# A change to a kernel

A Trainium2 kernel in raw Bass. Each change is traced through the code before it is run; then its result is given, and at the end why.

## The inputs

The reference program's inputs, by name, type and shape:

~~~text
x: float32 [32, 256, 64]
adj: float32 [256, 256]
L0_gnn_weight: float32 [320, 64]
L0_gnn_bias: float32 [64]
L1_gnn_Wh: float32 [8, 64, 128]
L1_gnn_bh: float32 [8, 128]
L1_gnn_W_out: float32 [1024, 64]
L1_gnn_b_out: float32 [64]
~~~

## The kernel

This version passes the check below. Parts that the changes do not touch are left out, as marked.

~~~python
import concourse.bass as bass
from concourse import mybir
from contextlib import ExitStack
P = 128
NEG_INF = 1e16
SLOPE = 0.01
EPS = 1e-5
MIX = "mix"
SLOTS = [0, 1, 2, 3, 4, 5, MIX, 6, 7]
LAG = dict(y=0, y_hi=0, y_lo=0, scores=0, values=1, weighted=1, mask=1, masked=2, shifted=1, transposed=2,
           exp=2, applied=3, reciprocal=3, normalised=3, part_hi=4, part_lo=3, back=4, back_sb=5,
           projected=5, biased=5, leaky=6, out_hi=6, out_lo=5, out=6)
def graph_block(nc, x, adj, l0_w, l0_b, wh, bh, w_out, b_out, out):
    F32 = mybir.dt.float32
    F32R = mybir.dt.float32r
    ALU = mybir.AluOpType
    ACT = mybir.ActivationFunctionType
    AX = mybir.AxisListType
    B, N, K = x.shape
    HEADS, _, D = wh.shape
    T = N // P
    NM = l0_w.shape[0] // K
    CB = 8
    CHUNKS = B // CB
    PAIRS = CB // 2
    BK = CB * K
    ctx = ExitStack()
    with ctx:
        def sb(name, shape, dt=F32):
            return ctx.enter_context(nc.sbuf_tensor(name, shape, dt))
        def sem(name):
            return ctx.enter_context(nc.semaphore(name))
        bank = [ctx.enter_context(nc.psum_tensor(f"bank{i}", [P, 512], F32)) for i in range(8)]
        ident = sb("ident", [P, P])
# ... lines 35 to 42 left out
        head_wt = sb("head_wt", [D, HEADS, 2, K])
        head_b_rows = sb("head_b_rows", [HEADS, D])
        head_b = sb("head_b", [D, HEADS])
        head_hi = sb("head_hi", [P, HEADS, D], F32R)
        head_lo = sb("head_lo", [P, HEADS, D], F32R)
        gram = sb("gram", [P, HEADS, P], F32R)
        out_w = sb("out_w", [P, HEADS, K])
        out_parts = sb("out_parts", [P, HEADS, 2, K], F32R)
        out_b = sb("out_b", [P, K])
# ... lines 52 to 76 left out
        pz = sb("pz", [P, 3, T, K])
        y = sb("y", [P, 2, N], F32R)
        pz_parts = sb("pz_parts", [P, 2, T, 2, K], F32R)
        pzt = sb("pzt", [P, 2, N], F32R)
        cat_raw = sb("cat_raw", [D, 2, N])
        cat = sb("cat", [D, 2, N])
        cat_hi = sb("cat_hi", [D, 2, N], F32R)
        cat_lo = sb("cat_lo", [D, 2, N], F32R)
        m_parts = sb("m_parts", [K, 2, N])
        m_ht = sb("m_ht", [K, N])
        m_hv = sb("m_hv", [P, T, K + 1])
        m_o = sb("m_o", [P, T, K])
        m_l = sb("m_l", [P, T, K])
        Y, HV, SC, ST, AV, CT, WO, ZT = bank
# ... lines 91 to 115 left out
        s_wt_sb = sem("head_weights_t_in_sbuf")
        s_w_hi = sem("head_weights_high")
        s_w_lo = sem("head_weights_low")
        s_gram = sem("gram_done")
        s_gram_hi = sem("gram_high")
        s_gram_lo = sem("gram_low")
# ... lines 122 to 128 left out
        a_av = sem("applied")
        a_rs = sem("reciprocal")
        a_pz = sem("normalised")
        h_y = sem("head_y_done")
        h_y_hi = sem("head_y_high")
        h_y_lo = sem("head_y_low")
        h_pz_hi = sem("head_normalised_high")
        h_pz_lo = sem("head_normalised_low")
        h_zt = sem("head_normalised_transposed")
        h_zt_sb = sem("head_normalised_t_in_sbuf")
        h_ct = sem("head_projected")
        h_cat = sem("head_projected_with_bias")
        h_lk = sem("head_leaky")
        h_cat_hi = sem("head_leaky_high")
        h_cat_lo = sem("head_leaky_low")
        h_wo = sem("head_projected_out")
        m_read = sem("mix_projection_read_out")
        m_ht_sb = sem("mix_ht_in_sbuf")
        m_tr = sem("mix_values_transposed")
        m_hv_sb = sem("mix_values_in_sbuf")
        m_bias = sem("mix_output_with_bias")
# ... lines 150 to 152 left out
        s_apart = sem("apart")
        MIX_AT = SLOTS.index(MIX)
        class Slot:
# ... lines 156 to 169 left out
            def at_or_later(self, n):
                return type(self.g) is not int or self.n >= n
            def after(self, heads):
                return type(self.g) is not int or self.heads > heads
            def head_before(self, k):
                at = self.at
                while k:
                    at -= 1
                    if SLOTS[at] != MIX:
                        k -= 1
                return slot_at(self.r, at)
        def slot_at(b, at):
            while at < 0:
                at += len(SLOTS)
                b = b - 1
            return Slot(b, at)
        def at_stage(b, p, stage):
            s = slot_at(b, p - LAG[stage])
            return s if s.exists else None
        def head_at(b, p, stage):
            s = at_stage(b, p, stage)
            return None if s is None or s.is_mix else s
        def mix_at(b, p, stage):
            s = at_stage(b, p, stage)
            return s if s is not None and s.is_mix else None
        def last_in_tile(b, p, stage):
            for back in (3, 6):
                s = slot_at(b, p - LAG[stage] - back)
                if s.exists:
                    return s
        def rounds(engine, body):
            body(0)
            body(1)
            with nc.Fori(2, B, engines=[engine]) as b:
                body(b)
            body(B)
            body(B + 1)
        def apart(eng):
            eng.sem_inc(s_apart, 1)
        block = ctx.enter_context(nc.Block())
        @block.sync
        def _(sp):
            xv = x.rearrange("b (p t) k -> p b (t k)", t=T)
            xd = xs[:, :, :, :].rearrange("p b t k -> p b (t k)")
            sp.dma_start(adj_raw[:, :, :], adj.rearrange("(p t) m -> p t m", t=T)).then_inc(s_ld_adj, 16)
            for c in range(CHUNKS):
                sp.dma_start(xd[:, c * CB:(c + 1) * CB, :], xv[:, c * CB:(c + 1) * CB, :]).then_inc(s_ld_x[c], 16)
            ov = out.rearrange("b (p t) k -> p b (t k)", t=T)
            def store(g):
                sp.wait_ge(m_y, g + 1)
                sp.dma_start(ov[:, bass.ds(g, 1), :], xd[:, bass.ds(g, 1), :]).then_inc(s_out, 16)
            with nc.Fori(0, B, engines=[mybir.EngineType.SP]) as g:
                store(g)
            sp.wait_ge(s_out, 16 * B)
        @block.gpsimd
        def _(pool):
# ... lines 226 to 251 left out
            def shift(b, p):
                s = at_stage(b, p, "shifted")
                if s is None:
                    return
                pool.wait_ge(a_nv, s.n)
                apart(pool)
                for t in range(T):
                    here = nv[:, s.at % 3, t, :]
                    last = pool.tensor_scalar(here, here, -1.0, nmax[:, s.at % 3, t:t + 1], ALU.mult, ALU.add)
                last.then_inc(a_dd, 1)
            def product_low(b, p):
                s = at_stage(b, p, "part_lo")
                if s is None:
                    return
                if s.is_mix:
                    pool.wait_ge(a_pz, s.n)
                    apart(pool)
                    pool.tensor_tensor(m_o[:, :, :], pz[:, s.at % 3, :, :],
                                       out_b[:, :].unsqueeze(1).broadcast_to([P, T, K]), ALU.add).then_inc(m_bias, 1)
                    return
                pool.wait_ge(h_pz_hi, s.heads)
                apart(pool)
                pool.tensor_tensor(pz_parts[:, s.kind % 2, :, 1, :], pz[:, s.at % 3, :, :],
                                   pz_parts[:, s.kind % 2, :, 0, :].bitcast(F32), ALU.subtract).then_inc(h_pz_lo, 1)
            def out_low(b, p):
                s = at_stage(b, p, "out_lo")
                if s is None:
                    return
                if s.is_mix:
                    pool.wait_ge(m_lk, s.mixes)
                    apart(pool)
                    here = xs[:, bass.ds(s.g, 1), :, :].rearrange("p b t k -> p (b t) k")
                    pool.tensor_tensor(here, m_l[:, :, :], here, ALU.add).then_inc(m_y, 1)
                    return
                pool.wait_ge(h_cat_hi, s.heads)
                if s.after(2):
                    pool.wait_ge(h_wo, s.heads - 2)
                apart(pool)
                pool.tensor_tensor(cat_lo[:, s.kind % 2, :], cat[:, s.kind % 2, :],
                                   cat_hi[:, s.kind % 2, :].bitcast(F32), ALU.subtract).then_inc(h_cat_lo, 1)
            def attend(b):
                for p in range(len(SLOTS)):
                    shift(b, p)
                    product_low(b, p)
                    out_low(b, p)
            rounds(mybir.EngineType.Pool, attend)
        @block.scalar
        def _(act):
            def ln_act(n):
                act.wait_ge(s_ln, 4 * n + 2)
                act.activation(sq[:, :, :, :], hn[:, n % 2, :, :, :], ACT.Square).then_inc(s_ln_sq, 1)
                act.wait_ge(s_ln, 4 * n + 3)
                act.activation(ln_std[:, :], ln_var[:, :], ACT.Sqrt, scale=1.0 / K, bias=eps[:, :]).then_inc(s_ln_std, 1)
            def adj_copy():
                act.wait_ge(s_adj_tp, 1)
                act.activation(adj_t[:, :, :].rearrange("p t n -> p (t n)"), bank[0][:, :], ACT.Copy).then_inc(s_adj_t, 1)
# ... lines 308 to 324 left out
            for c in range(CHUNKS):
                conv_act(c)
                if c + 2 < CHUNKS:
                    ln_act(c + 2)
            act.activation(head_hi[:, :, :], head_w[:, :, :], ACT.Copy).then_inc(s_w_hi, 1)
            act.activation(out_parts[:, :, 0, :], out_w[:, :, :], ACT.Copy).then_inc(s_w_hi, 1)
            act.wait_ge(s_wt, 1)
            for r in range(2):
                act.activation(head_wt[:, :, r, :], bank[0][:, :].rearrange("d (h k) -> d h k", h=HEADS),
                               ACT.Copy).then_inc(s_wt_sb, 1)
            act.activation(head_b[:, :], bank[1][:, 0:HEADS], ACT.Copy).then_inc(s_wt_sb, 1)
            for i in range(2):
                act.wait_ge(s_gram, i + 1)
                act.activation(gram[:, 4 * i:4 * i + 4, :].rearrange("p h k -> p (h k)"), bank[2 + i][:, :],
                               ACT.Copy).then_inc(s_gram_hi, 1)
            def doubled(c):
                act.wait_ge(s_hn, CHUNKS + T * (c + 1))
                if c >= 2:
                    act.wait_ge(s_xt, PAIRS * (c - 1))
                zc = z[:, c * CB:(c + 1) * CB, :, 0:K].rearrange("p b t k -> p t b k")
                for r in range(2):
                    act.activation(z_two[c % 2][:, :, :, r, :], zc, ACT.Copy).then_inc(s_two, 1)
# ... lines 347 to 350 left out
            for i in range(B // 2):
                act.wait_ge(s_xt, i + 1)
                act.activation(zt_hi[:, 2 * i:2 * i + 2, :].rearrange("k b n -> k (b n)"), bank[i % 2][:, :],
                               ACT.Copy).then_inc(s_xt_hi, 1)
                if i % PAIRS == PAIRS - 1 and i // PAIRS + 2 < CHUNKS:
                    ln_act(CHUNKS + i // PAIRS + 2)
                    doubled(i // PAIRS + 2)
            def y_high(b, p):
                s = at_stage(b, p, "y_hi")
                if s is None:
                    return
                if s.is_mix:
                    act.wait_ge(h_wo, (s.g + 1) * HEADS)
                    for r in range(2):
                        last = act.activation(m_parts[:, r, :], WO[r * K:(r + 1) * K, 0:N], ACT.Copy)
                    last.then_inc(m_read, 1)
                    return
                act.wait_ge(h_y, s.heads)
                if s.after(2):
                    act.wait_ge(a_sc, s.head_before(2).n)
                act.activation(y[:, s.kind % 2, :], Y[:, 0:N], ACT.Copy).then_inc(h_y_hi, 1)
            def values(b, p):
                s = mix_at(b, p, "values")
                if s is not None:
                    act.wait_ge(m_tr, s.mixes)
                    act.activation(m_hv[:, :, 0:K], HV[:, 0:T * K].rearrange("p (t k) -> p t k", t=T),
                                   ACT.Copy).then_inc(m_hv_sb, 1)
            def exponentials(b, p):
                s = at_stage(b, p, "exp")
                if s is None:
                    return
                act.wait_ge(a_st, s.n)
                before = last_in_tile(b, p, "exp")
                if before is not None:
                    act.wait_ge(a_av, before.n)
                act.activation(pt[:, s.at % 3, :, :].rearrange("p t n -> p (t n)"), ST[:, :], ACT.Exp).then_inc(a_pt, 1)
            def normalise(b, p):
                s = at_stage(b, p, "normalised")
                if s is None:
                    return
                act.wait_ge(a_rs, s.n)
                before = last_in_tile(b, p, "normalised")
                if before is not None:
                    act.wait_ge(m_bias if before.is_mix else h_pz_lo, before.mixes if before.is_mix else before.heads)
                for t in range(T):
                    last = act.activation(pz[:, s.at % 3, t, :], AV[:, t * (K + 1):t * (K + 1) + K], ACT.Copy,
                                          scale=rs[:, s.at % 3, t:t + 1])
                last.then_inc(a_pz, 1)
            def product_high(b, p):
                s = head_at(b, p, "part_hi")
                if s is None:
                    return
                act.wait_ge(a_pz, s.n)
                if s.after(2):
                    act.wait_ge(h_zt, s.heads - 2)
                act.activation(pz_parts[:, s.kind % 2, :, 0, :], pz[:, s.at % 3, :, :], ACT.Copy).then_inc(h_pz_hi, 1)
            def back_to_sbuf(b, p):
                s = head_at(b, p, "back_sb")
                if s is None:
                    return
                act.wait_ge(h_zt, s.heads)
                if s.after(2):
                    act.wait_ge(h_ct, s.heads - 2)
                act.activation(pzt[:, s.kind % 2, :], ZT[:, 0:N], ACT.Copy).then_inc(h_zt_sb, 1)
            def add_bias(b, p):
                s = head_at(b, p, "biased")
                if s is None:
                    return
                act.wait_ge(h_ct, s.heads)
                if s.after(2):
                    act.wait_ge(h_lk, s.heads - 2)
                act.activation(cat_raw[:, s.kind % 2, :], CT[:, 0:N], ACT.Identity, bias=head_b[:, s.kind:s.kind + 1])\
                   .then_inc(h_cat, 1)
            def out_high(b, p):
                s = head_at(b, p, "out_hi")
                if s is None:
                    return
                act.wait_ge(h_lk, s.heads)
                if s.after(2):
                    act.wait_ge(h_wo, s.heads - 2)
                act.activation(cat_hi[:, s.kind % 2, :], cat[:, s.kind % 2, :], ACT.Copy).then_inc(h_cat_hi, 1)
            def attend(b):
                for p in range(len(SLOTS)):
                    back_to_sbuf(b, p)
                    values(b, p)
                    product_high(b, p)
                    y_high(b, p)
                    out_high(b, p)
                    normalise(b, p)
                    exponentials(b, p)
                    add_bias(b, p)
            rounds(mybir.EngineType.Activation, attend)
        @block.vector
        def _(dve):
# ... lines 445 to 462 left out
                def wide(a):
                    return a[:, :].unsqueeze(2).broadcast_to([P, CB * T, K])
# ... lines 465 to 482 left out
            def first_norm(c):
                dve.wait_ge(s_ld_x[c], 16)
                if c >= 2:
                    dve.wait_ge(s_pt, 2 * (c - 1))
                layernorm(c, c)
            first_norm(0)
            first_norm(1)
            for c in range(CHUNKS):
                for t in range(T):
                    dve.wait_ge(s_cm, 3 * T * c + 2 * T + t + 1)
                    dve.wait_ge(s_xb, c + 1)
                    dve.tensor_tensor(xs[:, c * CB:(c + 1) * CB, t, :],
                                      bank[6 + t][:, :].rearrange("p (b k) -> p b k", b=CB),
                                      xb[:, c % 2, :, t, :], ALU.add).then_inc(s_x1, 1)
                if c + 2 < CHUNKS:
                    first_norm(c + 2)
            dve.wait_ge(s_w_hi, 2)
            dve.tensor_tensor(head_lo[:, :, :], head_w[:, :, :], head_hi[:, :, :].bitcast(F32), ALU.subtract).then_inc(s_w_lo, 1)
            dve.tensor_tensor(out_parts[:, :, 1, :], out_w[:, :, :], out_parts[:, :, 0, :].bitcast(F32), ALU.subtract).then_inc(s_w_lo, 1)
            for i in range(2):
                dve.wait_ge(s_gram_hi, i + 1)
                part = gram[K:P, 4 * i:4 * i + 4, :].rearrange("p h k -> p (h k)")
                dve.tensor_tensor(part, bank[2 + i][K:P, :], part.bitcast(F32), ALU.subtract).then_inc(s_gram_lo, 1)
            def low_parts(c):
                for i in range(c * PAIRS, (c + 1) * PAIRS):
                    dve.wait_ge(s_xt_hi, i + 1)
                    dve.tensor_tensor(zt_lo[:, 2 * i:2 * i + 2, :].rearrange("k b n -> k (b n)"), bank[i % 2][:, :],
                                      zt_hi[:, 2 * i:2 * i + 2, :].bitcast(F32).rearrange("k b n -> k (b n)"),
                                      ALU.subtract).then_inc(s_xt_lo, 1)
# ... lines 512 to 517 left out
            def weigh(b, p):
                s = at_stage(b, p, "weighted")
                if s is not None:
                    dve.wait_ge(a_sc, s.n)
                    dve.tensor_tensor(u[:, s.at % 3, :, :].rearrange("p t n -> p (t n)"), SC[:, :],
                                      neg_adj[:, :, :].rearrange("p t n -> p (t n)"), ALU.mult).then_inc(a_u, 1)
            def mask(b, p):
                s = at_stage(b, p, "mask")
                if s is not None:
                    dve.wait_ge(a_u, s.n)
                    if s.at_or_later(2):
                        dve.wait_ge(a_nv, s.n - 1)
                    dve.tensor_scalar(msk[:, :, :].rearrange("p t n -> p (t n)"),
                                      u[:, s.at % 3, :, :].rearrange("p t n -> p (t n)"), 0.0, NEG_INF,
                                      ALU.is_equal, ALU.mult).then_inc(a_msk, 1)
            def masked(b, p):
                s = at_stage(b, p, "masked")
                if s is None:
                    return
                dve.wait_ge(a_msk, s.n)
                before = last_in_tile(b, p, "masked")
                if before is not None:
                    dve.wait_ge(a_st, before.n)
                apart(dve)
                for t in range(T):
                    last = dve.tensor_tensor_reduce(nv[:, s.at % 3, t, :], msk[:, t, :], u[:, s.at % 3, t, :], 1.0, 3e38,
                                                    ALU.add, ALU.min, nmax[:, s.at % 3, t:t + 1])
                last.then_inc(a_nv, 1)
            def y_low(b, p):
                s = at_stage(b, p, "y_lo")
                if s is None:
                    return
                if s.is_mix:
                    dve.wait_ge(m_read, s.mixes)
                    dve.tensor_tensor(m_ht[:, :], m_parts[:, 0, :], m_parts[:, 1, :], ALU.add).then_inc(m_ht_sb, 1)
                    return
                dve.wait_ge(h_y_hi, s.heads)
                low = y[K:P, s.kind % 2, :]
                dve.tensor_tensor(low, Y[K:P, 0:N], low.bitcast(F32), ALU.subtract).then_inc(h_y_lo, 1)
            def reciprocal(b, p):
                s = at_stage(b, p, "reciprocal")
                if s is None:
                    return
                dve.wait_ge(a_av, s.n)
                before = last_in_tile(b, p, "reciprocal")
                if before is not None:
                    dve.wait_ge(a_pz, before.n)
                dve.reciprocal(rs[:, s.at % 3, :], AV[:, K:T * (K + 1):K + 1]).then_inc(a_rs, 1)
            def leaky(b, p):
                s = at_stage(b, p, "leaky")
                if s is None:
                    return
                if s.is_mix:
                    dve.wait_ge(m_bias, s.mixes)
                    dve.scalar_tensor_tensor(m_l[:, :, :], m_o[:, :, :], SLOPE, m_o[:, :, :],
                                             ALU.mult, ALU.max).then_inc(m_lk, 1)
                    return
                dve.wait_ge(h_cat, s.heads)
                if s.after(2):
                    dve.wait_ge(h_cat_lo, s.heads - 2)
                dve.scalar_tensor_tensor(cat[:, s.kind % 2, :], cat_raw[:, s.kind % 2, :], SLOPE,
                                         cat_raw[:, s.kind % 2, :], ALU.mult, ALU.max).then_inc(h_lk, 1)
            def attend(b):
                for p in range(len(SLOTS)):
                    masked(b, p)
                    weigh(b, p)
                    leaky(b, p)
                    mask(b, p)
                    reciprocal(b, p)
                    y_low(b, p)
            rounds(mybir.EngineType.DVE, attend)
        @block.tensor
        def _(pe):
# ... lines 591 to 634 left out
            for h in range(HEADS):
                pe.transpose(bank[0][:, h * K:(h + 1) * K], head_w[0:K, h, :], ident[0:K, 0:K])
            pe.transpose(bank[1][:, 0:HEADS], head_b_rows[:, :], ident[0:HEADS, 0:HEADS]).then_inc(s_wt, 1)
            pe.wait_ge(s_wt_sb, 3)
            for i in range(2):
                for h in range(4 * i, 4 * i + 4):
                    two = head_wt[:, h, :, :].rearrange("d r k -> d (r k)")
                    last = pe.matmul(bank[2 + i][:, (h % 4) * P:(h % 4 + 1) * P], two, two, start=True, stop=True)
                last.then_inc(s_gram, 1)
# ... lines 644 to 655 left out
            pe.wait_ge(s_gram_lo, 2)
            pe.wait_ge(s_w_lo, 2)
            pe.wait_ge(s_negadj, 1)
            def weights_y(b, p):
                s = head_at(b, p, "y")
                if s is None:
                    return
                if s.after(1):
                    pe.wait_ge(h_y_lo, s.heads - 1)
                for i, part in enumerate((zt_hi, zt_lo)):
                    last = pe.matmul(Y[:, 0:N], gram[:, s.kind, :], part[:, bass.ds(s.g, 1), :].rearrange("k b n -> k (b n)"),
                                     start=(i == 0), stop=(i == 1))
                last.then_inc(h_y, 1)
            def scores(b, p):
                s = at_stage(b, p, "scores")
                if s is None:
                    return
                pe.wait_ge(m_ht_sb if s.is_mix else h_y_lo, s.mixes if s.is_mix else s.heads)
                if s.at_or_later(2):
                    pe.wait_ge(a_u, s.n - 1)
                if s.is_mix:
                    apart(pe)
                    for t in range(T):
                        last = pe.matmul(SC[:, t * N:(t + 1) * N], m_ht[:, t * P:(t + 1) * P], m_ht[:, :],
                                         start=True, stop=True)
                    last.then_inc(a_sc, 1)
                    for t in range(T):
                        last = pe.transpose(HV[:, t * K:(t + 1) * K], m_ht[:, t * P:(t + 1) * P], ident[0:K, 0:K])
                    last.then_inc(m_tr, 1)
                    return
                for t in range(T):
                    for i, part in enumerate((zt_hi, zt_lo)):
                        last = pe.matmul(SC[:, t * N:(t + 1) * N], y[:, s.kind % 2, t * P:(t + 1) * P],
                                         part[:, bass.ds(s.g, 1), :].rearrange("k b n -> k (b n)"),
                                         start=(i == 0), stop=(i == 1))
                last.then_inc(a_sc, 1)
            def transpose(b, p):
                s = at_stage(b, p, "transposed")
                if s is None:
                    return
                pe.wait_ge(a_dd, s.n)
                if s.at_or_later(2):
                    pe.wait_ge(a_pt, s.n - 1)
                for col in range(T):
                    for t in range(T):
                        last = pe.transpose(ST[:, col * N + t * P:col * N + (t + 1) * P],
                                            nv[:, s.at % 3, t, col * P:(col + 1) * P], ident[:, :])
                last.then_inc(a_st, 1)
            def apply(b, p):
                s = at_stage(b, p, "applied")
                if s is None:
                    return
                pe.wait_ge(a_pt, s.n)
                if s.is_mix:
                    pe.wait_ge(m_hv_sb, s.mixes)
                if s.at_or_later(2):
                    pe.wait_ge(a_pz, s.n - 1)
                for t in range(T):
                    for m in range(T):
                        val = m_hv[:, m, :] if s.is_mix else z[:, bass.ds(s.g, 1), m, :].rearrange("p b k -> p (b k)")
                        last = pe.matmul(AV[:, t * (K + 1):(t + 1) * (K + 1)], pt[:, s.at % 3, m, t * P:(t + 1) * P],
                                         val, start=(m == 0), stop=(m == T - 1))
                last.then_inc(a_av, 1)
            def transpose_back(b, p):
                s = head_at(b, p, "back")
                if s is None:
                    return
                pe.wait_ge(h_pz_lo, s.heads)
                if s.after(1):
                    pe.wait_ge(h_zt_sb, s.heads - 1)
                for t in range(T):
                    last = pe.transpose(ZT[:, t * P:(t + 1) * P],
                                        pz_parts[:, s.kind % 2, t, :, :].bitcast(F32).rearrange("p r k -> p (r k)"),
                                        ident[:, :])
                last.then_inc(h_zt, 1)
            def project(b, p):
                s = head_at(b, p, "projected")
                if s is None:
                    return
                pe.wait_ge(h_zt_sb, s.heads)
                if s.after(1):
                    pe.wait_ge(h_cat, s.heads - 1)
                for i, part in enumerate((head_hi, head_lo)):
                    last = pe.matmul(CT[:, 0:N], part[:, s.kind, :], pzt[:, s.kind % 2, :], start=(i == 0), stop=(i == 1))
                last.then_inc(h_ct, 1)
            def project_out(b, p):
                s = head_at(b, p, "out")
                if s is None:
                    return
                pe.wait_ge(h_cat_lo, s.heads)
                if s.kind == 0 and s.after(1):
                    pe.wait_ge(m_read, s.g)
                two = out_parts[:, s.kind, :, :].rearrange("d r k -> d (r k)")
                for i, part in enumerate((cat_hi, cat_lo)):
                    last = pe.matmul(WO[:, 0:N], two, part[:, s.kind % 2, :], start=(s.kind == 0 and i == 0),
                                     stop=(s.kind == HEADS - 1 and i == 1), skip_group_check=True)
                last.then_inc(h_wo, 1)
            def attend(b):
                for p in range(len(SLOTS)):
                    weights_y(b, p)
                    apply(b, p)
                    project(b, p)
                    transpose(b, p)
                    transpose_back(b, p)
                    scores(b, p)
                    project_out(b, p)
            rounds(mybir.EngineType.PE, attend)
_INS = ["x", "adj", "L0_gnn_weight", "L0_gnn_bias", "L1_gnn_Wh", "L1_gnn_bh", "L1_gnn_W_out", "L1_gnn_b_out"]
_OUTS = [((32, 256, 64), "float32")]
def kernel(**inputs):
# ... lines 766 to 771 left out
    for name in _INS:
        a = _np.ascontiguousarray(inputs[name])
        arrays[f"in_{name}_dram"] = a
        args.append(nc.dram_tensor(f"in_{name}_dram", a.shape, _mybir.dt.from_np(a.dtype), kind="ExternalInput").ap())
    for i, (shape, dtype) in enumerate(_OUTS):
        dt = _mybir.dt.from_np(_np.dtype(dtype))
        args.append(nc.dram_tensor(f"out_{i}_dram", shape, dt, kind="ExternalOutput").ap())
# ... lines 779 to 783 left out
~~~

## The check

Each version is built for the chip and then run in the instruction-level simulator with its race detector on. The run must end, and the outputs must be finite and agree with the reference within bounds. A version can fail by a data race, a semaphore race, a deadlock, NaN or inf, wrong values, a read of memory that it has not written, or a refusal by the build. The simulator fills memory that was never written with NaN and refuses most reads of bytes that still belong to an earlier tile.

## Change 1, to the kernel above

~~~diff
--- before.py
+++ after.py
@@ -6,10 +6,10 @@
 SLOPE = 0.01
 EPS = 1e-5
 MIX = "mix"
-SLOTS = [0, 1, 2, 3, 4, 5, MIX, 6, 7]
-LAG = dict(y=0, y_hi=0, y_lo=0, scores=0, values=1, weighted=1, mask=1, masked=2, shifted=1, transposed=2,
-           exp=2, applied=3, reciprocal=3, normalised=3, part_hi=4, part_lo=3, back=4, back_sb=5,
-           projected=5, biased=5, leaky=6, out_hi=6, out_lo=5, out=6)
+SLOTS = [0, 1, 2, 3, 4, 5, 6, 7, MIX]
+LAG = dict(y=0, y_hi=0, read=-1, y_lo=0, scores=1, values=2, weighted=1, mask=2, masked=2, shifted=0,
+           transposed=3, exp=3, applied=4, reciprocal=4, normalised=4, mix_bias=2, back=4, part_hi=5,
+           part_lo=6, projected=7, biased=6, leaky=6, mix_leaky=6, residual=5, out=8)
 def graph_block(nc, x, adj, l0_w, l0_b, wh, bh, w_out, b_out, out):
     F32 = mybir.dt.float32
     F32R = mybir.dt.float32r
@@ -42,12 +42,11 @@
         head_w = sb("head_w", [P, HEADS, D])
         head_wt = sb("head_wt", [D, HEADS, 2, K])
         head_b_rows = sb("head_b_rows", [HEADS, D])
-        head_b = sb("head_b", [D, HEADS])
+        head_b = sb("head_b", [D, 2, HEADS])
         head_hi = sb("head_hi", [P, HEADS, D], F32R)
         head_lo = sb("head_lo", [P, HEADS, D], F32R)
-        gram = sb("gram", [P, HEADS, P], F32R)
+        gram = sb("gram", [P, HEADS, K], F32R)
         out_w = sb("out_w", [P, HEADS, K])
-        out_parts = sb("out_parts", [P, HEADS, 2, K], F32R)
         out_b = sb("out_b", [P, K])
         eps = sb("eps", [P, 1])
         xs = sb("xs", [P, B, T, K])
@@ -74,17 +73,14 @@
         nmax = sb("nmax", [P, 3, T])
         pt = sb("pt", [P, 3, T, N])
         rs = sb("rs", [P, 3, T])
-        pz = sb("pz", [P, 3, T, K])
+        pz = sb("pz", [P, 2, T, 2, K])
         y = sb("y", [P, 2, N], F32R)
-        pz_parts = sb("pz_parts", [P, 2, T, 2, K], F32R)
         pzt = sb("pzt", [P, 2, N], F32R)
-        cat_raw = sb("cat_raw", [D, 2, N])
+        cat_raw = sb("cat_raw", [D, 2, 2, N])
         cat = sb("cat", [D, 2, N])
-        cat_hi = sb("cat_hi", [D, 2, N], F32R)
-        cat_lo = sb("cat_lo", [D, 2, N], F32R)
-        m_parts = sb("m_parts", [K, 2, N])
         m_ht = sb("m_ht", [K, N])
         m_hv = sb("m_hv", [P, T, K + 1])
+        m_pz = sb("m_pz", [P, T, K])
         m_o = sb("m_o", [P, T, K])
         m_l = sb("m_l", [P, T, K])
         Y, HV, SC, ST, AV, CT, WO, ZT = bank
@@ -129,20 +125,16 @@
         a_av = sem("applied")
         a_rs = sem("reciprocal")
         a_pz = sem("normalised")
-        h_y = sem("head_y_done")
+        p_y = sem("pair_y_done")
+        p_zt = sem("pair_normalised_transposed")
         h_y_hi = sem("head_y_high")
         h_y_lo = sem("head_y_low")
-        h_pz_hi = sem("head_normalised_high")
-        h_pz_lo = sem("head_normalised_low")
-        h_zt = sem("head_normalised_transposed")
-        h_zt_sb = sem("head_normalised_t_in_sbuf")
+        h_pzt_hi = sem("head_normalised_t_high")
+        h_pzt_lo = sem("head_normalised_t_low")
         h_ct = sem("head_projected")
         h_cat = sem("head_projected_with_bias")
         h_lk = sem("head_leaky")
-        h_cat_hi = sem("head_leaky_high")
-        h_cat_lo = sem("head_leaky_low")
         h_wo = sem("head_projected_out")
-        m_read = sem("mix_projection_read_out")
         m_ht_sb = sem("mix_ht_in_sbuf")
         m_tr = sem("mix_values_transposed")
         m_hv_sb = sem("mix_values_in_sbuf")
@@ -167,6 +159,11 @@
                 self.mixes = self.g + 1
                 if not self.is_mix:
                     self.heads = self.g * HEADS + (self.kind + 1)
+                    self.pairs = self.g * (HEADS // 2) + (self.kind // 2 + 1)
+                    self.half = self.kind // 2 % 2
+                    self.odd = self.kind % 2
+                    self.rows = slice(self.odd * K, (self.odd + 1) * K)
+                    self.other_rows = slice((1 - self.odd) * K, (2 - self.odd) * K)
             def at_or_later(self, n):
                 return type(self.g) is not int or self.n >= n
             def after(self, heads):
@@ -182,6 +179,9 @@
             while at < 0:
                 at += len(SLOTS)
                 b = b - 1
+            while at >= len(SLOTS):
+                at -= len(SLOTS)
+                b = b + 1
             return Slot(b, at)
         def at_stage(b, p, stage):
             s = slot_at(b, p - LAG[stage])
@@ -259,41 +259,36 @@
                     here = nv[:, s.at % 3, t, :]
                     last = pool.tensor_scalar(here, here, -1.0, nmax[:, s.at % 3, t:t + 1], ALU.mult, ALU.add)
                 last.then_inc(a_dd, 1)
-            def product_low(b, p):
-                s = at_stage(b, p, "part_lo")
-                if s is None:
-                    return
-                if s.is_mix:
+            def mix_bias(b, p):
+                s = mix_at(b, p, "mix_bias")
+                if s is not None:
                     pool.wait_ge(a_pz, s.n)
                     apart(pool)
-                    pool.tensor_tensor(m_o[:, :, :], pz[:, s.at % 3, :, :],
-                                       out_b[:, :].unsqueeze(1).broadcast_to([P, T, K]), ALU.add).then_inc(m_bias, 1)
-                    return
-                pool.wait_ge(h_pz_hi, s.heads)
+                    pool.tensor_tensor(m_o[:, :, :], m_pz[:, :, :], out_b[:, :].unsqueeze(1).broadcast_to([P, T, K]),
+                                       ALU.add).then_inc(m_bias, 1)
+            def leaky(b, p):
+                s = head_at(b, p, "leaky")
+                if s is None:
+                    return
+                pool.wait_ge(h_cat, s.heads)
+                if s.after(2):
+                    pool.wait_ge(h_wo, s.heads - 2)
                 apart(pool)
-                pool.tensor_tensor(pz_parts[:, s.kind % 2, :, 1, :], pz[:, s.at % 3, :, :],
-                                   pz_parts[:, s.kind % 2, :, 0, :].bitcast(F32), ALU.subtract).then_inc(h_pz_lo, 1)
-            def out_low(b, p):
-                s = at_stage(b, p, "out_lo")
-                if s is None:
-                    return
-                if s.is_mix:
+                pool.tensor_tensor(cat[:, s.odd, :], cat_raw[:, s.odd, 0, :], cat_raw[:, s.odd, 1, :],
+                                   ALU.subtract).then_inc(h_lk, 1)
+            def residual(b, p):
+                s = mix_at(b, p, "residual")
+                if s is not None:
                     pool.wait_ge(m_lk, s.mixes)
                     apart(pool)
                     here = xs[:, bass.ds(s.g, 1), :, :].rearrange("p b t k -> p (b t) k")
                     pool.tensor_tensor(here, m_l[:, :, :], here, ALU.add).then_inc(m_y, 1)
-                    return
-                pool.wait_ge(h_cat_hi, s.heads)
-                if s.after(2):
-                    pool.wait_ge(h_wo, s.heads - 2)
-                apart(pool)
-                pool.tensor_tensor(cat_lo[:, s.kind % 2, :], cat[:, s.kind % 2, :],
-                                   cat_hi[:, s.kind % 2, :].bitcast(F32), ALU.subtract).then_inc(h_cat_lo, 1)
             def attend(b):
                 for p in range(len(SLOTS)):
+                    leaky(b, p)
+                    mix_bias(b, p)
+                    residual(b, p)
                     shift(b, p)
-                    product_low(b, p)
-                    out_low(b, p)
             rounds(mybir.EngineType.Pool, attend)
         @block.scalar
         def _(act):
@@ -327,16 +322,14 @@
                 if c + 2 < CHUNKS:
                     ln_act(c + 2)
             act.activation(head_hi[:, :, :], head_w[:, :, :], ACT.Copy).then_inc(s_w_hi, 1)
-            act.activation(out_parts[:, :, 0, :], out_w[:, :, :], ACT.Copy).then_inc(s_w_hi, 1)
             act.wait_ge(s_wt, 1)
             for r in range(2):
                 act.activation(head_wt[:, :, r, :], bank[0][:, :].rearrange("d (h k) -> d h k", h=HEADS),
                                ACT.Copy).then_inc(s_wt_sb, 1)
-            act.activation(head_b[:, :], bank[1][:, 0:HEADS], ACT.Copy).then_inc(s_wt_sb, 1)
-            for i in range(2):
-                act.wait_ge(s_gram, i + 1)
-                act.activation(gram[:, 4 * i:4 * i + 4, :].rearrange("p h k -> p (h k)"), bank[2 + i][:, :],
-                               ACT.Copy).then_inc(s_gram_hi, 1)
+            act.activation(head_b[:, 0, :], bank[1][:, 0:HEADS], ACT.Copy)
+            act.activation(head_b[:, 1, :], bank[1][:, 0:HEADS], ACT.Copy, scale=-SLOPE).then_inc(s_wt_sb, 1)
+            act.wait_ge(s_gram, 1)
+            act.activation(gram[:, :, :].rearrange("p h k -> p (h k)"), bank[2][:, :], ACT.Copy).then_inc(s_gram_hi, 1)
             def doubled(c):
                 act.wait_ge(s_hn, CHUNKS + T * (c + 1))
                 if c >= 2:
@@ -355,20 +348,19 @@
                 if i % PAIRS == PAIRS - 1 and i // PAIRS + 2 < CHUNKS:
                     ln_act(CHUNKS + i // PAIRS + 2)
                     doubled(i // PAIRS + 2)
+            def read(b, p):
+                s = mix_at(b, p, "read")
+                if s is not None:
+                    act.wait_ge(h_wo, (s.g + 1) * HEADS)
+                    act.activation(m_ht[:, :], WO[0:K, 0:N], ACT.Copy).then_inc(m_ht_sb, 1)
             def y_high(b, p):
-                s = at_stage(b, p, "y_hi")
-                if s is None:
-                    return
-                if s.is_mix:
-                    act.wait_ge(h_wo, (s.g + 1) * HEADS)
-                    for r in range(2):
-                        last = act.activation(m_parts[:, r, :], WO[r * K:(r + 1) * K, 0:N], ACT.Copy)
-                    last.then_inc(m_read, 1)
-                    return
-                act.wait_ge(h_y, s.heads)
+                s = head_at(b, p, "y_hi")
+                if s is None:
+                    return
+                act.wait_ge(p_y, s.pairs)
                 if s.after(2):
                     act.wait_ge(a_sc, s.head_before(2).n)
-                act.activation(y[:, s.kind % 2, :], Y[:, 0:N], ACT.Copy).then_inc(h_y_hi, 1)
+                act.activation(y[s.rows, s.odd, :], Y[s.rows, 0:N], ACT.Copy).then_inc(h_y_hi, 1)
             def values(b, p):
                 s = mix_at(b, p, "values")
                 if s is not None:
@@ -389,29 +381,21 @@
                 if s is None:
                     return
                 act.wait_ge(a_rs, s.n)
-                before = last_in_tile(b, p, "normalised")
-                if before is not None:
-                    act.wait_ge(m_bias if before.is_mix else h_pz_lo, before.mixes if before.is_mix else before.heads)
-                for t in range(T):
-                    last = act.activation(pz[:, s.at % 3, t, :], AV[:, t * (K + 1):t * (K + 1) + K], ACT.Copy,
+                if not s.is_mix and s.after(4):
+                    act.wait_ge(p_zt, s.pairs - 2)
+                for t in range(T):
+                    here = m_pz[:, t, :] if s.is_mix else pz[:, s.half, t, s.odd, :]
+                    last = act.activation(here, AV[:, t * (K + 1):t * (K + 1) + K], ACT.Copy,
                                           scale=rs[:, s.at % 3, t:t + 1])
                 last.then_inc(a_pz, 1)
             def product_high(b, p):
                 s = head_at(b, p, "part_hi")
                 if s is None:
                     return
-                act.wait_ge(a_pz, s.n)
-                if s.after(2):
-                    act.wait_ge(h_zt, s.heads - 2)
-                act.activation(pz_parts[:, s.kind % 2, :, 0, :], pz[:, s.at % 3, :, :], ACT.Copy).then_inc(h_pz_hi, 1)
-            def back_to_sbuf(b, p):
-                s = head_at(b, p, "back_sb")
-                if s is None:
-                    return
-                act.wait_ge(h_zt, s.heads)
+                act.wait_ge(p_zt, s.pairs)
                 if s.after(2):
                     act.wait_ge(h_ct, s.heads - 2)
-                act.activation(pzt[:, s.kind % 2, :], ZT[:, 0:N], ACT.Copy).then_inc(h_zt_sb, 1)
+                act.activation(pzt[s.rows, s.odd, :], ZT[s.rows, 0:N], ACT.Copy).then_inc(h_pzt_hi, 1)
             def add_bias(b, p):
                 s = head_at(b, p, "biased")
                 if s is None:
@@ -419,25 +403,18 @@
                 act.wait_ge(h_ct, s.heads)
                 if s.after(2):
                     act.wait_ge(h_lk, s.heads - 2)
-                act.activation(cat_raw[:, s.kind % 2, :], CT[:, 0:N], ACT.Identity, bias=head_b[:, s.kind:s.kind + 1])\
-                   .then_inc(h_cat, 1)
-            def out_high(b, p):
-                s = head_at(b, p, "out_hi")
-                if s is None:
-                    return
-                act.wait_ge(h_lk, s.heads)
-                if s.after(2):
-                    act.wait_ge(h_wo, s.heads - 2)
-                act.activation(cat_hi[:, s.kind % 2, :], cat[:, s.kind % 2, :], ACT.Copy).then_inc(h_cat_hi, 1)
+                source = CT[:, 0:N]
+                act.activation(cat_raw[:, s.odd, 0, :], source, ACT.Relu, bias=head_b[:, 0, s.kind:s.kind + 1])
+                act.activation(cat_raw[:, s.odd, 1, :], source, ACT.Relu, bias=head_b[:, 1, s.kind:s.kind + 1],
+                               scale=-SLOPE).then_inc(h_cat, 1)
             def attend(b):
                 for p in range(len(SLOTS)):
-                    back_to_sbuf(b, p)
+                    y_high(b, p)
                     values(b, p)
-                    product_high(b, p)
-                    y_high(b, p)
-                    out_high(b, p)
                     normalise(b, p)
                     exponentials(b, p)
+                    read(b, p)
+                    product_high(b, p)
                     add_bias(b, p)
             rounds(mybir.EngineType.Activation, attend)
         @block.vector
@@ -496,13 +473,11 @@
                                       xb[:, c % 2, :, t, :], ALU.add).then_inc(s_x1, 1)
                 if c + 2 < CHUNKS:
                     first_norm(c + 2)
-            dve.wait_ge(s_w_hi, 2)
+            dve.wait_ge(s_w_hi, 1)
             dve.tensor_tensor(head_lo[:, :, :], head_w[:, :, :], head_hi[:, :, :].bitcast(F32), ALU.subtract).then_inc(s_w_lo, 1)
-            dve.tensor_tensor(out_parts[:, :, 1, :], out_w[:, :, :], out_parts[:, :, 0, :].bitcast(F32), ALU.subtract).then_inc(s_w_lo, 1)
-            for i in range(2):
-                dve.wait_ge(s_gram_hi, i + 1)
-                part = gram[K:P, 4 * i:4 * i + 4, :].rearrange("p h k -> p (h k)")
-                dve.tensor_tensor(part, bank[2 + i][K:P, :], part.bitcast(F32), ALU.subtract).then_inc(s_gram_lo, 1)
+            dve.wait_ge(s_gram_hi, 1)
+            part = gram[K:P, :, :].rearrange("p h k -> p (h k)")
+            dve.tensor_tensor(part, bank[2][K:P, :], part.bitcast(F32), ALU.subtract).then_inc(s_gram_lo, 1)
             def low_parts(c):
                 for i in range(c * PAIRS, (c + 1) * PAIRS):
                     dve.wait_ge(s_xt_hi, i + 1)
@@ -544,16 +519,12 @@
                                                     ALU.add, ALU.min, nmax[:, s.at % 3, t:t + 1])
                 last.then_inc(a_nv, 1)
             def y_low(b, p):
-                s = at_stage(b, p, "y_lo")
-                if s is None:
-                    return
-                if s.is_mix:
-                    dve.wait_ge(m_read, s.mixes)
-                    dve.tensor_tensor(m_ht[:, :], m_parts[:, 0, :], m_parts[:, 1, :], ALU.add).then_inc(m_ht_sb, 1)
+                s = head_at(b, p, "y_lo")
+                if s is None:
                     return
                 dve.wait_ge(h_y_hi, s.heads)
-                low = y[K:P, s.kind % 2, :]
-                dve.tensor_tensor(low, Y[K:P, 0:N], low.bitcast(F32), ALU.subtract).then_inc(h_y_lo, 1)
+                dve.tensor_tensor(y[s.other_rows, s.odd, :], Y[s.rows, 0:N], y[s.rows, s.odd, :].bitcast(F32),
+                                  ALU.subtract).then_inc(h_y_lo, 1)
             def reciprocal(b, p):
                 s = at_stage(b, p, "reciprocal")
                 if s is None:
@@ -563,27 +534,27 @@
                 if before is not None:
                     dve.wait_ge(a_pz, before.n)
                 dve.reciprocal(rs[:, s.at % 3, :], AV[:, K:T * (K + 1):K + 1]).then_inc(a_rs, 1)
-            def leaky(b, p):
-                s = at_stage(b, p, "leaky")
-                if s is None:
-                    return
-                if s.is_mix:
+            def mix_leaky(b, p):
+                s = mix_at(b, p, "mix_leaky")
+                if s is not None:
                     dve.wait_ge(m_bias, s.mixes)
                     dve.scalar_tensor_tensor(m_l[:, :, :], m_o[:, :, :], SLOPE, m_o[:, :, :],
                                              ALU.mult, ALU.max).then_inc(m_lk, 1)
-                    return
-                dve.wait_ge(h_cat, s.heads)
-                if s.after(2):
-                    dve.wait_ge(h_cat_lo, s.heads - 2)
-                dve.scalar_tensor_tensor(cat[:, s.kind % 2, :], cat_raw[:, s.kind % 2, :], SLOPE,
-                                         cat_raw[:, s.kind % 2, :], ALU.mult, ALU.max).then_inc(h_lk, 1)
+            def product_low(b, p):
+                s = head_at(b, p, "part_lo")
+                if s is None:
+                    return
+                dve.wait_ge(h_pzt_hi, s.heads)
+                dve.tensor_tensor(pzt[s.other_rows, s.odd, :], ZT[s.rows, 0:N],
+                                  pzt[s.rows, s.odd, :].bitcast(F32), ALU.subtract).then_inc(h_pzt_lo, 1)
             def attend(b):
                 for p in range(len(SLOTS)):
+                    mask(b, p)
+                    mix_leaky(b, p)
+                    product_low(b, p)
+                    reciprocal(b, p)
                     masked(b, p)
                     weigh(b, p)
-                    leaky(b, p)
-                    mask(b, p)
-                    reciprocal(b, p)
                     y_low(b, p)
             rounds(mybir.EngineType.DVE, attend)
         @block.tensor
@@ -636,11 +607,10 @@
                 pe.transpose(bank[0][:, h * K:(h + 1) * K], head_w[0:K, h, :], ident[0:K, 0:K])
             pe.transpose(bank[1][:, 0:HEADS], head_b_rows[:, :], ident[0:HEADS, 0:HEADS]).then_inc(s_wt, 1)
             pe.wait_ge(s_wt_sb, 3)
-            for i in range(2):
-                for h in range(4 * i, 4 * i + 4):
-                    two = head_wt[:, h, :, :].rearrange("d r k -> d (r k)")
-                    last = pe.matmul(bank[2 + i][:, (h % 4) * P:(h % 4 + 1) * P], two, two, start=True, stop=True)
-                last.then_inc(s_gram, 1)
+            for h in range(HEADS):
+                two = head_wt[:, h, :, :].rearrange("d r k -> d (r k)")
+                last = pe.matmul(bank[2][:, h * K:(h + 1) * K], two, head_wt[:, h, 0, :], start=True, stop=True)
+            last.then_inc(s_gram, 1)
             for i in range(B // 2):
                 c = i // PAIRS
                 pe.wait_ge(s_two, 2 * (c + 1))
@@ -653,19 +623,20 @@
                                             z_two[c % 2][:, t, g, :, :].rearrange("p r k -> p (r k)"), ident[:, :])
                 last.then_inc(s_xt, 1)
             pe.wait_ge(s_xt_lo, B // 2)
-            pe.wait_ge(s_gram_lo, 2)
-            pe.wait_ge(s_w_lo, 2)
+            pe.wait_ge(s_gram_lo, 1)
+            pe.wait_ge(s_w_lo, 1)
             pe.wait_ge(s_negadj, 1)
             def weights_y(b, p):
                 s = head_at(b, p, "y")
-                if s is None:
+                if s is None or s.odd:
                     return
                 if s.after(1):
                     pe.wait_ge(h_y_lo, s.heads - 1)
+                two = gram[:, s.kind:s.kind + 2, :].rearrange("k h m -> k (h m)")
                 for i, part in enumerate((zt_hi, zt_lo)):
-                    last = pe.matmul(Y[:, 0:N], gram[:, s.kind, :], part[:, bass.ds(s.g, 1), :].rearrange("k b n -> k (b n)"),
+                    last = pe.matmul(Y[:, 0:N], two, part[:, bass.ds(s.g, 1), :].rearrange("k b n -> k (b n)"),
                                      start=(i == 0), stop=(i == 1))
-                last.then_inc(h_y, 1)
+                last.then_inc(p_y, 1)
             def scores(b, p):
                 s = at_stage(b, p, "scores")
                 if s is None:
@@ -685,7 +656,7 @@
                     return
                 for t in range(T):
                     for i, part in enumerate((zt_hi, zt_lo)):
-                        last = pe.matmul(SC[:, t * N:(t + 1) * N], y[:, s.kind % 2, t * P:(t + 1) * P],
+                        last = pe.matmul(SC[:, t * N:(t + 1) * N], y[:, s.odd, t * P:(t + 1) * P],
                                          part[:, bass.ds(s.g, 1), :].rearrange("k b n -> k (b n)"),
                                          start=(i == 0), stop=(i == 1))
                 last.then_inc(a_sc, 1)
@@ -718,47 +689,44 @@
                 last.then_inc(a_av, 1)
             def transpose_back(b, p):
                 s = head_at(b, p, "back")
-                if s is None:
-                    return
-                pe.wait_ge(h_pz_lo, s.heads)
-                if s.after(1):
-                    pe.wait_ge(h_zt_sb, s.heads - 1)
+                if s is None or not s.odd:
+                    return
+                pe.wait_ge(a_pz, s.n)
+                if s.after(2):
+                    pe.wait_ge(h_pzt_lo, s.heads - 2)
                 for t in range(T):
                     last = pe.transpose(ZT[:, t * P:(t + 1) * P],
-                                        pz_parts[:, s.kind % 2, t, :, :].bitcast(F32).rearrange("p r k -> p (r k)"),
-                                        ident[:, :])
-                last.then_inc(h_zt, 1)
+                                        pz[:, s.half, t, :, :].rearrange("p h k -> p (h k)"), ident[:, :])
+                last.then_inc(p_zt, 1)
             def project(b, p):
                 s = head_at(b, p, "projected")
                 if s is None:
                     return
-                pe.wait_ge(h_zt_sb, s.heads)
+                pe.wait_ge(h_pzt_lo, s.heads)
                 if s.after(1):
                     pe.wait_ge(h_cat, s.heads - 1)
                 for i, part in enumerate((head_hi, head_lo)):
-                    last = pe.matmul(CT[:, 0:N], part[:, s.kind, :], pzt[:, s.kind % 2, :], start=(i == 0), stop=(i == 1))
+                    last = pe.matmul(CT[:, 0:N], part[:, s.kind, :], pzt[:, s.odd, :],
+                                     start=(i == 0), stop=(i == 1))
                 last.then_inc(h_ct, 1)
             def project_out(b, p):
                 s = head_at(b, p, "out")
                 if s is None:
                     return
-                pe.wait_ge(h_cat_lo, s.heads)
+                pe.wait_ge(h_lk, s.heads)
                 if s.kind == 0 and s.after(1):
-                    pe.wait_ge(m_read, s.g)
-                two = out_parts[:, s.kind, :, :].rearrange("d r k -> d (r k)")
-                for i, part in enumerate((cat_hi, cat_lo)):
-                    last = pe.matmul(WO[:, 0:N], two, part[:, s.kind % 2, :], start=(s.kind == 0 and i == 0),
-                                     stop=(s.kind == HEADS - 1 and i == 1), skip_group_check=True)
-                last.then_inc(h_wo, 1)
+                    pe.wait_ge(m_ht_sb, s.g)
+                pe.matmul(WO[0:K, 0:N], out_w[:, s.kind, :], cat[:, s.odd, :], start=(s.kind == 0),
+                          stop=(s.kind == HEADS - 1), skip_group_check=True).then_inc(h_wo, 1)
             def attend(b):
                 for p in range(len(SLOTS)):
                     weights_y(b, p)
+                    project(b, p)
                     apply(b, p)
-                    project(b, p)
                     transpose(b, p)
-                    transpose_back(b, p)
                     scores(b, p)
                     project_out(b, p)
+                    transpose_back(b, p)
             rounds(mybir.EngineType.PE, attend)
 _INS = ["x", "adj", "L0_gnn_weight", "L0_gnn_bias", "L1_gnn_Wh", "L1_gnn_bh", "L1_gnn_W_out", "L1_gnn_b_out"]
 _OUTS = [((32, 256, 64), "float32")]
~~~

### Trace

1. Hunks in order.
- `SLOTS` moves MIX from index 6 to 8; `LAG` is rewritten, with `read=-1` new.
- `head_b` becomes [D,2,HEADS], `gram` [P,HEADS,K], `pz` [P,2,T,2,K], `cat_raw` [D,2,2,N]; `m_pz` is new; `out_parts`, `pz_parts`, `cat_hi`, `cat_lo`, `m_parts` go.
- Semaphores: `p_y`, `p_zt`, `h_pzt_hi`, `h_pzt_lo` come in; `h_y`, `h_pz_*`, `h_zt*`, `h_cat_hi/lo`, `m_read` go.
- `Slot` gains `pairs`, `half`, `odd`, `rows`, `other_rows`; `slot_at` folds upward.
- Pool: `leaky` by subtraction, `mix_bias`, `residual`.
- ACT: `read`, half-row `y_high` and `product_high`, two Relus in `add_bias`.
- DVE: cross-half `y_low` and `product_low`, new order.
- PE: Gram in bank 2 only, paired `weights_y` and `transpose_back`, fp32 `project_out`.

2. Are MIX and its sources aligned? Head 7 of round r-1 is slot 9r-2; `out=8` puts it at position 9r+6. MIX of round r is slot 9r+8, read at 9r+7, waiting `h_wo >= (s.g + 1) * HEADS`. The old layout (head 7 out at 9r+5, MIX at 9r+6) means g=r-1, which still fits. The constructor's `n` and `exists` are partly left out; `MIX_AT` is still taken from `SLOTS.index(MIX)`. At p=8, `read` folds to slot 0 of b+1, a head, so `mix_at` drops it.

3. Do the new lags close a cycle? Take position P.
- PE starts with `weights_y`(P), waiting for y_lo(P-1) at DVE P-1, then `project`(P-7), waiting for part_lo at DVE P-1.
- That frees ACT P-1's last call, `add_bias`(P-7); its lag 6 against 7 is only a skew. ACT P then runs `y_high`(P).
- PE `apply`(P-4) needs exp at ACT P-1; DVE P `reciprocal`(P-4) follows, then ACT `normalise`(P-4).
- PE `transpose`(P-3) needs `shift` at Pool P-3. That Pool position needs masked(P-3) at DVE P-1, `a_pz` of P-5 at ACT P-1 and `m_lk` of P-8 at DVE P-2: all earlier.
- ACT `exponentials`(P-3) follows; PE `scores`(P-1) needs DVE P-1, or for MIX the read at ACT P-2.
- `project_out`(P-8) needs `leaky` at Pool P-2, which is first in its position and needs h_cat from ACT P-2.
- `transpose_back`(P-4) is last on PE and needs ACT P's `normalise`, which precedes `product_high`. For even slot P-5, its pair's `p_zt` comes from this same call.

Every edge points backward in this listing, so no cycle is found.

4. First and last trips. Head 0: `weights_y` has heads=1 and does not wait; `p_y` becomes 1 and serves heads 0 and 1. Head 2 waits `h_y_lo >= 2`. A middle trip, g=5 kind 0: heads 41, wait 40, pairs 21. The final MIX slot 9B+8 ends with `mix_leaky` at 9B+14, before the last position 9B+17.

5. Last MIX: `last_in_tile` looks at slots 5 and 2 of round B, both absent, so no explicit wait exists. The earlier user of tile 2 is MIX of round B-1. Its PE transpose at 9B+2 and apply at 9B+3 precede head 7's output at 9B+6. `read` waits for that output and all new MIX work follows `m_ht_sb`; its `normalise` at ACT 9B+3 precedes `read` at 9B+7. Ordered.

6. `m_pz` has lost the old wait on `m_bias`. Can a new `normalise` overwrite it while Pool reads? MIX M's `normalise` depends through `a_rs`, `a_av`, `a_pt` and `a_st` on `a_dd` of M, raised by Pool's `shift` at position M. The previous `mix_bias` ran at M-7 on Pool; each core takes its share in order and an increment needs all eight cores. Closed by `last.then_inc(a_dd, 1)`.

7. Other reuse.
- `pz` half h is reused after two pairs: kind 4 has pairs=3 and waits `p_zt >= 1`; four pairs per graph keep the parity.
- `pzt` waits `h_ct >= heads-2`; `cat_raw` waits `h_lk >= heads-2`; `cat` waits `h_wo >= heads-2`.
- `y` waits `a_sc` of `head_before(2)`; for kind 0 of round 1 that steps over the absent MIX to kind 6, n=7.
- ZT is rewritten after `h_pzt_lo >= heads-2`, the previous odd head: pair 2 waits for 2.
- CT waits `h_cat >= heads-1`, carried by the second Relu on in-order ACT.
- WO is restarted at kind 0 only after `m_ht_sb >= g`.

8. Bank conflict in Y: ACT may read `Y[64:128]` for the odd head while DVE reads `Y[0:64]` for the even one; nothing orders them. The same holds in ZT. The Trainium skill's PSUM page says collisions are per bank × 32-partition quadrant and that different quadrants of one bank run clean. Rows 0-63 and 64-127 share none. Within one half, `h_y_hi` and `h_pzt_hi` order the two readers. The residue is a checker that looks at whole banks.

9. Operand legality: `y_low` reads PSUM and SBUF both at partition 64 (or 0) and writes at the other half. The skill's VectorE page forbids neither this nor one PSUM input, and its hang model concerns two SBUF inputs starting in different quadrants; here only one is in SBUF. Pool's operands are all SBUF. `project_out` multiplies fp32 [D,K] by fp32 [D,N]; the start at kind 0 is the only clear of the WO bank during the group.

10. Values.
- `gram[:, kind:kind+2, :]` is 128 columns, so Y rows 0-63 are the even head and 64-127 the odd.
- For odd heads the high part sits in the upper rows and the low part below. The other operand carries both copies of z (`z_two` writes r=0 and 1), so the sum does not care.
- `pzt` meets `head_hi`, whose two halves already multiplied a high and a low part with the same weights.
- relu(x+b) - relu(-0.01x-0.01b) is leaky ReLU, and `head_b[:, 1, :]` holds -0.01b.
- `out_w` and `cat` now enter unsplit as fp32.

11. Setup counts. `s_wt_sb` gets 2+1=3, matching PE's wait; the plain head_b write precedes the increment on ACT. `s_gram`, `s_gram_hi`, `s_gram_lo`, `s_w_hi` and `s_w_lo` each reach 1 and are awaited at 1. Eight 64-column results fill bank 2 exactly (512). SC reuses it after `s_gram_lo`.

12. PE now reads `out_w` itself. The load and its wait are left out. The old ACT copy read `out_w` right after `head_hi`, so a wait on ACT stands before it; PE follows through `s_w_hi`, DVE and `s_w_lo`, unless that wait lay in a removed line, and the removed lines show none.

13. Weighing: no fault was followed to failure. The riskiest access is the overlapping ACT and DVE reads of Y and ZT, closed by the disjoint `s.rows` slices; next is `m_pz`, closed by `a_dd`. The forecast is a pass, with a small remainder on a bank-level conflict or the unseen `n`.

Verdict before the run: it passes the check (chance of passing: 83 in 100).

### Result

The version passed the check.

## Why change 1 passed

A near version failed with a data race:

~~~text
PsumBankConflict: PSUM bank conflict (core 0): PE WRITE(bank0) and the earlier Activation READ(bank0) both use PSUM bank 0, partitions 64-95, and nothing orders them: the earlier instruction is Activation instruction #73 and engine PE is only synchronized with Activation instructions through #72.
Prior Instruction I-539 : ACT Activation wait:S[pair_y_done]>=1 out=[dt.float32r@y_set+33024:[[512, 64], [1, 256]]] in=[dt.float32@bank0_set+32768:[[512, 64], [1, 256]], 0, 1, 0] func=ActivationFunctionType.Copy  update:S[head_y_high]++1
[cut]
~~~

From that version to this one (the hunks that bear on the fault; 5 others are left out):

~~~diff
--- before.py
+++ after.py
@@ -165,5 +165,4 @@
                     self.rows = slice(self.odd * K, (self.odd + 1) * K)
                     self.other_rows = slice((1 - self.odd) * K, (2 - self.odd) * K)
-                    self.columns = slice(self.half * N, (self.half + 1) * N)
             def at_or_later(self, n):
                 return type(self.g) is not int or self.n >= n
@@ -362,5 +361,5 @@
                 if s.after(2):
                     act.wait_ge(a_sc, s.head_before(2).n)
-                act.activation(y[s.rows, s.odd, :], Y[s.rows, s.columns], ACT.Copy).then_inc(h_y_hi, 1)
+                act.activation(y[s.rows, s.odd, :], Y[s.rows, 0:N], ACT.Copy).then_inc(h_y_hi, 1)
             def values(b, p):
                 s = mix_at(b, p, "values")
@@ -525,5 +524,5 @@
                     return
                 dve.wait_ge(h_y_hi, s.heads)
-                dve.tensor_tensor(y[s.other_rows, s.odd, :], Y[s.rows, s.columns], y[s.rows, s.odd, :].bitcast(F32),
+                dve.tensor_tensor(y[s.other_rows, s.odd, :], Y[s.rows, 0:N], y[s.rows, s.odd, :].bitcast(F32),
                                   ALU.subtract).then_inc(h_y_lo, 1)
             def reciprocal(b, p):
@@ -632,9 +631,9 @@
                 if s is None or s.odd:
                     return
-                if s.after(4):
-                    pe.wait_ge(h_y_lo, s.heads - 3)
+                if s.after(1):
+                    pe.wait_ge(h_y_lo, s.heads - 1)
                 two = gram[:, s.kind:s.kind + 2, :].rearrange("k h m -> k (h m)")
                 for i, part in enumerate((zt_hi, zt_lo)):
-                    last = pe.matmul(Y[:, s.columns], two, part[:, bass.ds(s.g, 1), :].rearrange("k b n -> k (b n)"),
+                    last = pe.matmul(Y[:, 0:N], two, part[:, bass.ds(s.g, 1), :].rearrange("k b n -> k (b n)"),
                                      start=(i == 0), stop=(i == 1))
                 last.then_inc(p_y, 1)
~~~

The easiest place to break is the rewrite of Y by the next pair. One `weights_y` now fills all 128 rows for two heads, and each head is read twice: by ACT in `y_high`, then by DVE in `y_low`. The guard is `pe.wait_ge(h_y_lo, s.heads - 1)`. Kind 2 has heads 3 and waits for 2. The second `h_y_lo` follows `dve.wait_ge(h_y_hi, s.heads)` at 2, so all four reads of the first pair are over.

The near version put alternate pairs in different `s.columns` of the same bank and waited only `if s.after(4)`, for `s.heads - 3`. Kind 2 then has no wait, and kind 4 waits for only 2. I-539 waits `pair_y_done` >= 1 and reads bank0 from offset 32768, which is row 64 at 512 elements a row: head 1's `y_high`. The PE instruction is not named; likely it is kind 2's matmul into columns 256-511. The bytes are disjoint, but the bank and partitions 64-95 are shared.

The deciding rule comes from the message and from the Trainium skill's PSUM page: engines must be ordered per bank and 32-partition quadrant, not per address. The passing kernel before the change used the same heads-minus-one wait. Neither version was run on a chip.

The trace in hindsight. The forecast was right. Steps 4 and 8 decide it. Step 4 counts "Head 2 waits `h_y_lo >= 2`", which recounts as 3 - 1, but does not say that this keeps PE off the bank ACT still reads. Step 13 ranks the ACT and DVE overlap first instead. One sentence of step 8 is too wide: "The same holds in ZT". For an even head in slot Q, DVE runs `product_low` and then `reciprocal` of slot Q+2 in position Q+6, and ACT's `normalise` in that position waits for that `a_rs` before `product_high` of slot Q+1. So the two ZT reads are ordered, except where slot Q+2 is absent, as the MIX slot is for kinds 6 and 7 of round 0.

Step 7's n=7 rests on the left-out part of the constructor, and step 12's wait for `out_w` on left-out lines. The pass removes both doubts for the simulator. Step 8's doubt about a whole-bank checker is settled too: the message names partitions 64-95, and the unordered half-row reads of Y passed.

To carry over. When alternate results are moved to different columns of one PSUM bank and the wait before the write is loosened, check that every earlier reader on another engine in that bank and quadrant is still ordered before the write. Disjoint columns do not separate them.
